# Attention, quantised gated feed-forward, state-space scan and top-two mixture of experts

A Trainium2 kernel in raw Bass, and a series of changes to it. Each change is traced through the code, then its result is given.

Five engine programs run side by side, ordered by counting semaphores. Attention makes 8 passes of 16 steps: the tensor engine writes scores to PSUM banks 4 to 6, the scalar engine exponentiates them into eight `prob` slots, and `products` accumulates into bank 7. After each half pass the scalar engine copies bank 7 into `o_sb`, and the sync engine stores it to `o_dram`, from which `num` and `den` are loaded later. The last stage loops over pairs of experts, 8 steps per trip: `first_product` fills banks 0 to 3, Gelu fills one of two `act_t` slots, `second_product` fills bank 4 or 5, and the vector engine adds that bank into `x`. In the passing kernel `s_o` and `s_o_out` start primed, by the memset of bank 7 and by `act.sem_inc`.

## The inputs

The reference program's inputs, by name, type and shape:

~~~text
L0_attn_x: float32 [2, 1024, 128]
L0_attn_Wq: float32 [128, 128]
L0_attn_bq: float32 [128]
L0_attn_Wk: float32 [128, 128]
L0_attn_bk: float32 [128]
L0_attn_Wv: float32 [128, 128]
L0_attn_bv: float32 [128]
L0_attn_Wo: float32 [128, 128]
L0_attn_bo: float32 [128]
L0_ffn_w_gate: float32 [352, 128]
L0_ffn_w_up: float32 [352, 128]
L0_ffn_w_down: float32 [128, 352]
L1_attn_log_A: float32 [128, 32]
L1_attn_B_w: float32 [32, 128]
L1_attn_B_b: float32 [32]
L1_attn_C_w: float32 [32, 128]
L1_attn_C_b: float32 [32]
L1_attn_D_skip: float32 [128]
L1_attn_dt_w: float32 [128, 128]
L1_attn_dt_b: float32 [128]
L1_ffn_gate_w: float32 [128, 8]
L1_ffn_w1: float32 [8, 128, 512]
L1_ffn_b1: float32 [8, 512]
L1_ffn_w2: float32 [8, 512, 128]
L1_ffn_b2: float32 [8, 128]
~~~

## The kernel

This version passes the check below. Parts that the changes do not touch are left out, as marked.

~~~python
from contextlib import ExitStack
import numpy as np
import concourse.bass as bass
from concourse import mybir
F32 = mybir.dt.float32
BF16 = mybir.dt.bfloat16
U32 = mybir.dt.uint32
ALU = mybir.AluOpType
ACT = mybir.ActivationFunctionType
AX = mybir.AxisListType
P = 128
BATCH = 2
SEQ = 1024
TOKENS = BATCH * SEQ
D = 128
TILES = TOKENS // P
BANK = 512
CHUNKS = TOKENS // BANK
EPS = 1e-5
HEADS = 16
HD = D // HEADS
QUAD = 4
PASSES = BATCH * HEADS // QUAD
QC = QUAD * HD
KT = SEQ // P
PARTS = 3
PROD = PARTS * PARTS * HD
ROWS = 96
ATT_SCALE = 1.0 / float(np.sqrt(np.float32(HD)))
VW = 16
STEPS = 2 * KT
MAX_TILES = [0, 0, 3, 2, 2, 3, 2, 2, 3, 2, 2, 3, 2, 2, 2, 2]
MIDS = [0.25, 0.75, 1.25, 1.75, 2.5, 3.5, 5.0]
JUMPS = [0.5, 0.5, 0.5, 0.5, 1.0, 1.0, 2.0]
FFN = 352
QB = 16
NSTATE = 32
EXPERTS = 8
HIDDEN = 512
HT = HIDDEN // P
WF = 6 * D + FFN
QMAX = 4 * FFN
def build_kernel(nc, i, out):
    ctx = ExitStack()
    def sb(name, shape, dt=F32, stack=ctx):
        return stack.enter_context(nc.sbuf_tensor(name, shape, dt))
    def sem(name):
        return ctx.enter_context(nc.semaphore(name))
    with ctx:
        ps = ctx.enter_context(nc.psum_tensor("ps", [P, 8, BANK], F32))
# ... lines 51 to 67 left out
        wgate = sb("wgate", [P, EXPERTS])
        b1r = sb("b1r", [EXPERTS * HT, P])
        b2 = sb("b2", [EXPERTS, D])
        tri = sb("tri", [P, EXPERTS, EXPERTS])
        ssm_t = sb("ssm_t", [P, 3, D])
        b1t = sb("b1t", [P, (EXPERTS + 2) * HT])
        b1_now = sb("b1_now", [P, 2, HT])
        phase = ExitStack()
        def sb(name, shape, dt=F32):
            return phase.enter_context(nc.sbuf_tensor(name, shape, dt))
# ... lines 78 to 88 left out
        parts = sb("parts", [P, 2, PARTS, BANK], BF16)
        v = sb("v", [P, PASSES, KT, QC])
        qs = [sb(f"qs{n}", [ROWS, 2, QUAD, BANK], BF16) for n in range(2)]
        ks = [sb(f"ks{n}", [ROWS, 2, QUAD, BANK], BF16) for n in range(2)]
        vq = [sb(f"vq{n}", [P, KT, QUAD, VW]) for n in range(2)]
        zrow = sb("zrow", [2, 2 * QUAD * BANK], BF16)
        prob = sb("prob", [P, 8, BANK])
        nmax = sb("nmax", [P, 2, 16])
# ... lines 97 to 124 left out
        w1 = sb("w1", [P, 2, HIDDEN])
        w2 = sb("w2", [P, 2, HT, D])
        act_t = sb("act_t", [P, 2, HT, BANK])
        lg = sb("lg", [P, TILES, EXPERTS])
        gt = sb("gt", [P, TILES, EXPERTS, EXPERTS])
# ... lines 130 to 136 left out
        q_dram = nc.dram_tensor("q_dram", (PASSES, PARTS, 2, QC, BANK), BF16, kind="Internal").ap()
        k_dram = nc.dram_tensor("k_dram", (PASSES, PARTS, 2, QC, BANK), BF16, kind="Internal").ap()
        o_dram = nc.dram_tensor("o_dram", (2, PASSES, QC, SEQ), F32, kind="Internal").ap()
# ... lines 140 to 168 left out
        s_st = sem("s_st")
        s_exp = sem("s_exp")
        s_pv = sem("s_pv")
        s_o = sem("s_o")
        s_o_out = [sem(f"s_o_out{n}") for n in range(2)]
        s_vq = sem("s_vq")
        s_od = sem("s_od")
# ... lines 176 to 227 left out
        s_l1 = sem("s_l1")
        s_gelu = sem("s_gelu")
        s_l2 = sem("s_l2")
        s_moe = sem("s_moe")
        s_acc = sem("s_acc")
        s_mstep = sem("s_mstep")
        block = ctx.enter_context(nc.Block())
        count = {"dve": 0, "pool": 0}
        def dve_step(ins):
            count["dve"] += 1
            ins.then_inc(s_v1, 1)
            nc.vector.wait_ge(s_v1, count["dve"])
        def pool_step(ins):
            count["pool"] += 1
            ins.then_inc(s_p1, 1)
            nc.gpsimd.wait_ge(s_p1, count["pool"])
        def bc(ap2, n):
            return ap2.unsqueeze(2).to_broadcast([ap2.shape[0], ap2.shape[1], n])
        def norm_dve_a(k, h):
            a, b = h * TILES // 2, (h + 1) * TILES // 2
            dve_step(nc.vector.tensor_reduce(stat[:, 0, a:b], x[:, a:b, :], AX.X, ALU.add))
            dve_step(nc.vector.tensor_scalar(stat[:, 1, a:b], stat[:, 0, a:b], 1.0 / D, None, ALU.mult))
            if k:
                nc.vector.wait_ge(s_turned, 4 * k)
            nc.vector.tensor_tensor(xc[:, a:b, :], x[:, a:b, :], bc(stat[:, 1, a:b], D),
                                    ALU.subtract).then_inc(s_centred, 1)
        def norm_dve_b(k, h):
            a, b = h * TILES // 2, (h + 1) * TILES // 2
            u = 2 * k + h
            nc.vector.wait_ge(s_squared, u + 1)
            nc.vector.tensor_reduce(stat[:, 2, a:b], sq[:, a:b, :], AX.X, ALU.add).then_inc(s_var, 1)
            nc.vector.wait_ge(s_rstd, u + 1)
            nc.vector.wait_ge(s_centred, u + 1)
            nc.vector.tensor_tensor(xc[:, a:b, :], xc[:, a:b, :], bc(stat[:, 3, a:b], D),
                                    ALU.mult).then_inc(s_normed, 1)
        def norm_act(k, h):
            a, b = h * TILES // 2, (h + 1) * TILES // 2
            u = 2 * k + h
            nc.scalar.wait_ge(s_centred, u + 1)
            if k:
                nc.scalar.wait_ge(s_var, u - 1)
            if k == 2:
                nc.scalar.wait_ge(s_turned, 8)
            nc.scalar.activation(sq[:, a:b, :], xc[:, a:b, :], ACT.Square).then_inc(s_squared, 1)
        def norm_pool(k, h):
            a, b = h * TILES // 2, (h + 1) * TILES // 2
            u = 2 * k + h
            nc.gpsimd.wait_ge(s_var, u + 1)
            if k:
                nc.gpsimd.wait_ge(s_normed, u - 1)
            pool_step(nc.gpsimd.tensor_scalar(stat[:, 3, a:b], stat[:, 2, a:b], 1.0 / D, EPS, ALU.mult, ALU.add))
            nc.gpsimd.tensor_tensor(stat[:, 3, a:b], stat[:, 3, a:b], expo[:, a:b], ALU.pow).then_inc(s_rstd, 1)
        def turn_pe(k, g):
            if k == 1:
                nc.tensor.wait_ge(s_quant, 1 + g // 2 + 1)
            else:
                nc.tensor.wait_ge(s_normed, 2 * k + g // 2 + 1)
            if k:
                nc.tensor.wait_ge(s_xt, 4 * (k - 1) + g + 1)
            for j in range(4):
                mm = nc.tensor.transpose(ps[:, g, j * P:(j + 1) * P], (sq if k == 1 else xc)[:, 4 * g + j, :], ident[:])
            mm.then_inc(s_turned, 1)
        def turn_act(k, g):
            nc.scalar.wait_ge(s_turned, 4 * k + g + 1)
            if k == 1:
                nc.scalar.wait_ge(s_v_ps, 4)
            if k == 2:
                nc.scalar.wait_ge(s_gu, TILES)
            if k == 3:
                nc.scalar.wait_ge(s_skip, BATCH)
            nc.scalar.activation(xt[:, g * BANK:(g + 1) * BANK], ps[:, g, :], ACT.Copy).then_inc(s_xt, 1)
# ... lines 299 to 313 left out
        def quant_act(n, w):
            nc.scalar.wait_ge(s_qx, n + 1)
            if n >= 2:
                nc.scalar.wait_ge(s_quant, n - 1)
            nc.scalar.activation(fa[:, n % 2, 0:w], fx[:, n % 2, 0:w], ACT.Abs).then_inc(s_qa, 1)
            nc.scalar.activation(fs[:, n % 2, 0:w], fx[:, n % 2, 0:w], ACT.Sign).then_inc(s_qa, 1)
# ... lines 320 to 340 left out
        N_CONST = 6 + 4 + 2
        N_W34 = 3 + 16 + 6
        @block.sync
        def _(sp):
# ... lines 345 to 379 left out
            for u in range(2 * CHUNKS):
                c, kind = divmod(u, 2)
                sp.wait_ge(s_part3, u + 1)
                dst = (q_dram, k_dram)[kind]
                for g in range(QUAD):
                    sp.dma_start(dst[4 * (c // 2) + g, :, c % 2].rearrange("n p t -> p n t"),
                                 parts[QC * g:QC * g + QC, u % 2]).then_inc(s_parts_out[u % 2], 16)
            def load(it, p):
                for a in range(PARTS):
                    for b in range(PARTS):
                        r = HD * (PARTS * a + b)
                        for s, src, n in ((qs, q_dram, a), (ks, k_dram, b)):
                            sp.dma_start(s[p][r:r + HD], src[bass.ds(it, 1), n].rearrange(
                                "o f (h d) t -> d (o f h) t", d=HD)).then_inc(s_qk, 16)
                sp.dma_start(qs[p][PROD:PROD + 2], zrow[:].rearrange("p (f h t) -> p f h t", f=2, h=QUAD)).then_inc(s_qk, 16)
            def store_maxima(it, p, half):
                sp.wait_ge(s_nmax, 2 * it + half + 1)
                for n in range(2):
                    for z in range(4):
                        sp.dma_start(
                            qs[p][PROD + n:PROD + n + 1, half].rearrange("p h (q t) -> p (h q) t", t=P)[:, :, 32 * z:32 * z + 32],
                            nmax_t[32 * z + 16 * n:32 * z + 16 * n + 16, half, :]).then_inc(s_nrow[half], 16)
            def store_out(it, half):
                sp.wait_ge(s_o, 2 * it + half + 2)
                for n in range(2):
                    for h in range(QUAD):
                        sp.dma_start(o_dram[n, bass.ds(it, 1), HD * h:HD * h + HD, half * BANK:(half + 1) * BANK].rearrange("o d t -> (o d) t"),
                                     o_sb[32 * h + HD * n:32 * h + HD * n + HD, half, :]).then_inc(s_o_out[half], 16)
            sp.wait_ge(s_parts_out[0], 16 * QUAD * CHUNKS)
            sp.wait_ge(s_parts_out[1], 16 * QUAD * CHUNKS)
            sp.wait_ge(s_set, 2)
            load(0, 0)
            load(1, 1)
            store_maxima(0, 0, 0)
            store_maxima(0, 0, 1)
            def one_pass(it, p, more, more2):
                if more:
                    store_maxima(it + 1, 1 - p, 0)
                store_out(it, 0)
                if more2:
                    sp.wait_ge(s_pv, STEPS * (it + 1))
                    load(it + 2, p)
                store_out(it, 1)
                if more:
                    store_maxima(it + 1, 1 - p, 1)
            with sp.Fori(0, PASSES // 2 - 1) as r:
                one_pass(2 * r, 0, True, True)
                one_pass(2 * r + 1, 1, True, True)
            one_pass(PASSES - 2, 0, True, False)
            one_pass(PASSES - 1, 1, False, False)
            for h in range(2):
                sp.wait_ge(s_o_out[h], 16 * (2 * QUAD * PASSES + 1))
            for b in range(BATCH):
                sp.dma_start(num[:, b * SEQ:(b + 1) * SEQ], o_dram[0, 4 * b:4 * b + 4].rearrange("q c t -> (q c) t")).then_inc(s_od, 16)
                if b:
                    sp.wait_ge(s_att, 1)
                sp.dma_start(den[:], o_dram[1, 4 * b:4 * b + 4].rearrange("q c t -> (q c) t")).then_inc(s_od, 16)
                sp.wait_ge(s_od, 32 * (b + 1))
            def load_expert(e, p):
                sp.dma_start(w1[:, p], i["L1_ffn_w1"][bass.ds(e, 1)].rearrange("o c h -> c (o h)")).then_inc(s_w12[p], 16)
                sp.dma_start(w2[:, p], i["L1_ffn_w2"][bass.ds(e, 1)].rearrange("o (t p) c -> p (o t) c", p=P)).then_inc(s_w12[p], 16)
            sp.wait_ge(s_skip, BATCH)
            sp.wait_ge(s_yt, 4)
            load_expert(0, 0)
            load_expert(1, 1)
            with sp.Fori(1, EXPERTS // 2) as r:
                for p in range(2):
                    sp.wait_ge(s_l2, CHUNKS * (2 * r + p - 1))
                    load_expert(2 * r + p, p)
            sp.wait_ge(s_moe, EXPERTS * CHUNKS)
            ov = out.rearrange("b (t p) c -> p (b t) c", p=P)
            sp.dma_start(ov, x[:]).then_inc(s_out, 16)
            sp.wait_ge(s_out, 16)
        @block.gpsimd
        def _(pool):
            pool_step(nc.gpsimd.memset(expo[:], -0.5))
            for h in range(2):
                norm_pool(0, h)
            pool.wait_ge(s_rstd, 2)
            pool_step(nc.gpsimd.memset(zrow[:], 0.0))
            for n in range(2):
                pool_step(nc.gpsimd.memset(qs[n][64:ROWS], 0.0))
                pool_step(nc.gpsimd.memset(ks[n][64:ROWS], 1.0))
            for n in range(2):
                nc.gpsimd.memset(vq[n][:], 1.0).then_inc(s_set, 1)
                pool.wait_ge(s_set, n + 1)
            for u in range(2 * CHUNKS):
                b = u % 2
                pool.wait_ge(s_part1, u + 1)
                nc.gpsimd.tensor_tensor(rest[:, b], rot[:, b, 2], parts[:, b, 0], ALU.subtract).then_inc(s_rest, 1)
                pool.wait_ge(s_rest, u + 1)
                pool.wait_ge(s_part2, u + 1)
                nc.gpsimd.tensor_tensor(parts[:, b, 2], rest[:, b], parts[:, b, 1], ALU.subtract).then_inc(s_part3, 1)
            def values(it, p):
                nc.gpsimd.tensor_copy(vq[p][:, :, :, 0:HD], v[:, bass.ds(it, 1)].rearrange(
                    "p o k (h d) -> p (o k) h d", d=HD)).then_inc(s_vq, 1)
            pool.wait_ge(s_v, 4)
            values(0, 0)
            values(1, 1)
            with pool.Fori(1, PASSES // 2) as r:
                for p in range(2):
                    pool.wait_ge(s_pv, STEPS * (2 * r + p - 1))
                    values(2 * r + p, p)
            norm_pool(1, 0)
            norm_pool(1, 1)
            norm_pool(2, 0)
            norm_pool(2, 1)
            def outflow(b, n, slot):
                m = NSTATE * b + n
                pool.wait_ge(s_scan, m + 1)
                pool.wait_ge(s_cs, m + 1)
                if not (isinstance(m, int) and m < 2):
                    pool.wait_ge(s_y3, m - 1)
                nc.gpsimd.tensor_tensor(hc[:, slot], hst[:, slot], cbr[:, slot], ALU.mult).then_inc(s_hc, 1)
            for b in range(BATCH):
                if b == 0:
                    outflow(0, 0, 0)
                    outflow(0, 1, 1)
                with pool.Fori(1 - b, NSTATE // 2) as k:
                    outflow(b, 2 * k, 0)
                    outflow(b, 2 * k + 1, 1)
            norm_pool(3, 0)
            norm_pool(3, 1)
        @block.scalar
        def _(act):
            for h in range(2):
                norm_act(0, h)
            act.wait_ge(s_wt_ps, 1)
            nc.scalar.activation(wt[:, 0:4, :], ps[:, 4, :], ACT.Copy).then_inc(s_wt, 1)
            nc.scalar.activation(wt[:, 4:6, :], ps[:, 5, 0:2 * D], ACT.Copy).then_inc(s_wt, 1)
            nc.scalar.activation(bsw[:], ps[:, 5, 2 * D:2 * D + 2], ACT.Copy).then_inc(s_wt, 1)
            for g in range(4):
                turn_act(0, g)
            for u in range(2 * CHUNKS):
                b = u % 2
                act.wait_ge(s_rope, u + 1)
                if u >= 2:
                    act.wait_ge(s_parts_out[b], 16 * QUAD * (u // 2))
                nc.scalar.activation(parts[:, b, 0], rot[:, b, 2], ACT.Copy).then_inc(s_part1, 1)
                act.wait_ge(s_rest, u + 1)
                nc.scalar.activation(parts[:, b, 1], rest[:, b], ACT.Copy).then_inc(s_part2, 1)
            def one_pass(it, first):
                for s in range(STEPS):
                    for j in range(4):
                        n = 4 * s + j
                        if j == 0 and s >= 2:
                            act.wait_ge(s_pv, STEPS * it + s - 1)
                        act.wait_ge(s_st, 4 * STEPS * it + n + 1)
                        nc.scalar.activation(prob[:, n % 8], ps[:, 4 + (first + n) % 3], ACT.Exp,
                                             scale=ATT_SCALE).then_inc(s_exp, 1)
                    if s == KT:
                        evacuate(it, 0)
                evacuate(it, 1)
            def evacuate(it, half):
                act.wait_ge(s_pv, STEPS * it + KT * (half + 1))
                act.wait_ge(s_o_out[half], 16 * (2 * QUAD * it + 1))
                nc.scalar.activation(o_sb[:, half], ps[:, 7], ACT.Copy).then_inc(s_o, 1)
            for half in range(2):
                act.sem_inc(s_o_out[half], 16)
            with act.Fori(0, PASSES // 2 - 1) as r:
                one_pass(2 * r, 0)
                one_pass(2 * r + 1, 4 * STEPS)
            one_pass(PASSES - 2, 0)
            one_pass(PASSES - 1, 4 * STEPS)
            norm_act(1, 0)
            norm_act(1, 1)
            quant_act(0, WF)
            quant_act(1, TOKENS // 2)
            act.wait_ge(s_wft_ps, 1)
            nc.scalar.activation(wgu_t[:], ps[:, 4:6, 0:FFN], ACT.Copy).then_inc(s_wft, 1)
            nc.scalar.activation(wd_t[:, 0:2], ps[:, 6, 0:2 * D].rearrange("p (t c) -> p t c", c=D), ACT.Copy).then_inc(s_wft, 1)
            nc.scalar.activation(wd_t[0:FFN - 2 * P, 2], ps[0:FFN - 2 * P, 6, 2 * D:3 * D], ACT.Copy).then_inc(s_wft, 1)
            turn_act(1, 0)
            turn_act(1, 1)
            quant_act(2, TOKENS // 2)
            turn_act(1, 2)
            turn_act(1, 3)
            def turned_hidden(g):
                for j in range(3):
                    rows = min(P, FFN - j * P)
                    act.wait_ge(s_ht_ps, 3 * g + j + 1)
                    if g:
                        act.wait_ge(s_down, g)
                    nc.scalar.activation(hid_t[0:rows, j], ps[0:rows, 4 + j], ACT.Copy).then_inc(s_ht, 1)
# ... lines 564 to 574 left out
            nc.scalar.activation(ssm_t[:], ps[:, 4, 0:3 * D].rearrange("p (t c) -> p t c", c=D), ACT.Copy).then_inc(s_dtw, 1)
            nc.scalar.activation(b1t[:, 0:EXPERTS * HT], ps[:, 4, 3 * D:3 * D + EXPERTS * HT], ACT.Copy).then_inc(s_dtw, 1)
            nc.scalar.activation(sel_b[:], sel[:], ACT.Copy).then_inc(s_selb, 1)
            norm_act(2, 0)
# ... lines 579 to 600 left out
            def factors(b, n, slot):
                m = NSTATE * b + n
                if not (isinstance(m, int) and m < 2):
                    act.wait_ge(s_scan, m - 1)
                act.wait_ge(s_a, 2)
                nc.scalar.activation(abar[:, slot], dt[:, b * SEQ:(b + 1) * SEQ], ACT.Exp,
                                     scale=a_neg[:, bass.ds(n, 1)]).then_inc(s_abar, 1)
                act.wait_ge(s_cb, m + 1)
                if not (isinstance(m, int) and m < 2):
                    act.wait_ge(s_hc, m - 1)
                nc.scalar.activation(cbr[:, slot], ps[:, 4:6], ACT.Copy).then_inc(s_cs, 1)
            act.wait_ge(s_a, 2)
            act.wait_ge(s_dt, 2 * BATCH)
            for b in range(BATCH):
                if b == 0:
                    factors(0, 0, 0)
                    factors(0, 1, 1)
                with act.Fori(1 - b, NSTATE // 2) as k:
                    factors(b, 2 * k, 0)
                    factors(b, 2 * k + 1, 1)
            norm_act(3, 0)
            norm_act(3, 1)
            for g in range(4):
                turn_act(3, g)
            act.wait_ge(s_diff, 1)
            nc.scalar.activation(top[:, 3], top[:, 2], ACT.Exp).then_inc(s_ediff, 1)
            act.wait_ge(s_combt_ps, 1)
            nc.scalar.activation(comb_t[:].rearrange("e (g t) -> e g t", t=BANK), ps[0:EXPERTS, 0:4], ACT.Copy).then_inc(s_combt, 1)
            with act.Fori(0, EXPERTS // 2) as k:
                for u in range(2 * CHUNKS):
                    m = 2 * CHUNKS * k + u
                    if u >= 2:
                        act.wait_ge(s_l2, m - 1)
                    if u % CHUNKS == 0:
                        act.wait_ge(s_b1_now, 2 * k + u // CHUNKS + 1)
                    for h in range(HT):
                        act.wait_ge(s_l1, HT * m + h + 1)
                        nc.scalar.activation(act_t[:, u % 2, h], ps[:, h], ACT.Gelu,
                                             bias=b1_now[:, u // CHUNKS, h:h + 1]).then_inc(s_gelu, 1)
                act.wait_ge(s_l2, 2 * CHUNKS * (k + 1))
        @block.vector
        def _(dve):
            nc.vector.memset(ps[:, 7], 0.0).then_inc(s_o, 1)
            nc.vector.memset(wf[:], 0.0).then_inc(s_wfz, 1)
            dve_step(nc.vector.memset(b1t[:, EXPERTS * HT:], 0.0))
            for h in range(2):
                dve.wait_ge(s_x[h], 16)
                norm_dve_a(0, h)
            for h in range(2):
                norm_dve_b(0, h)
            dve.wait_ge(s_const, 16 * N_CONST)
            dve.wait_ge(s_wt, 3)
            for u in range(2 * CHUNKS):
                c, kind = divmod(u, 2)
                b = u % 2
                t0 = (c % 2) * BANK
                dve.wait_ge(s_proj, u + 1)
                if u >= 2:
                    dve.wait_ge(s_rest, u - 1)
                nc.vector.scalar_tensor_tensor(rot[:, b, 0], ps[:, 4 + 2 * b], bqk[:, kind:kind + 1],
                                               cos[:, t0:t0 + BANK], ALU.add, ALU.mult)
                ins = nc.vector.scalar_tensor_tensor(rot[:, b, 1], ps[:, 5 + 2 * b], bsw[:, kind:kind + 1],
                                                     sin[:, t0:t0 + BANK], ALU.add, ALU.mult)
                ins.then_inc(s_rope_read, 1)
                dve.wait_ge(s_rope_read, u + 1)
# ... lines 666 to 674 left out
            def maxima(it):
                for half in range(2):
                    for n in range(16):
                        t = 16 * half + n
                        dve.wait_ge(s_score, 32 * it + t + 1)
                        nc.vector.tensor_reduce(nmax[:, half, n:n + 1], ps[:, 2 * (t % 2):2 * (t % 2) + 2, :],
                                                AX.XY, ALU.max, negate=True).then_inc(s_max, 1)
                    w = 2 * (2 * it + half)
                    dve.wait_ge(s_max, 32 * it + 16 * half + 16)
                    nc.vector.tensor_copy(nmax_p[:, 0:16], nmax[:, half]).then_inc(s_mstep, 1)
                    dve.wait_ge(s_mstep, w + 1)
                    nc.vector.tensor_tensor(nmax_p[:, 16:32], nmax[:, half], nmax_p[:, 0:16], ALU.subtract).then_inc(s_mstep, 1)
                    dve.wait_ge(s_mstep, w + 2)
                    dve.wait_ge(s_nrow[half], 128 * it)
                    nc.vector.transpose(nmax_t[:, half, :], nmax_p[:]).then_inc(s_nmax, 1)
            maxima(0)
            with dve.Fori(1, PASSES) as it:
                maxima(it)
            for b in range(BATCH):
# ... lines 694 to 717 left out
            def hidden(g):
                for t in range(4 * g, 4 * g + 4):
                    dve.wait_ge(s_silu, t + 1)
                    if g >= 2:
                        dve.wait_ge(s_qx, 3 + g - 1)
                    nc.vector.tensor_tensor(hid[:, g % 2, (t % 4) * FFN:(t % 4 + 1) * FFN], silu[:, t % 2],
                                            ps[:, 2 * (t % 2) + 1, 0:FFN], ALU.mult).then_inc(s_hid, 1)
                quant_scale(3 + g, hid[:, g % 2], (s_hid, 4 * g + 4))
            def down(g):
                dve.wait_ge(s_down, g + 1)
                nc.vector.tensor_tensor(x[:, 4 * g:4 * g + 4, :], x[:, 4 * g:4 * g + 4, :],
                                        ps[:, 7].rearrange("p (t c) -> p t c", c=D), ALU.add).then_inc(s_res, 1)
            hidden(0)
            for g in range(4):
                if g < 3:
                    hidden(g + 1)
                quant_grid(3 + g, hid_q[:, g % 2], (s_ht_ps, 3 * (g - 1)) if g >= 2 else None)
                if g:
                    down(g - 1)
# ... lines 737 to 761 left out
            def inflow(b, n, slot):
                m = NSTATE * b + n
                dve.wait_ge(s_bb, m + 1)
                if not (isinstance(m, int) and m < 2):
                    dve.wait_ge(s_scan, m - 1)
                nc.vector.tensor_tensor(dbx[:, slot].rearrange("p (k t) -> p k t", k=2),
                                        dtx[:, b * SEQ:(b + 1) * SEQ].rearrange("p (k t) -> p k t", k=2),
                                        ps[:, 2 * slot:2 * slot + 2], ALU.mult).then_inc(s_dbx, 1)
            def scan(b, n, slot):
                m = NSTATE * b + n
                dve.wait_ge(s_dbx, m + 1)
                dve.wait_ge(s_abar, m + 1)
                if not (isinstance(m, int) and m < 2):
                    dve.wait_ge(s_hc, m - 1)
                nc.vector.tensor_tensor_scan(hst[:, slot], abar[:, slot], dbx[:, slot], 0.0, ALU.mult, ALU.add).then_inc(s_scan, 1)
            def scan_pair(b, k):
                inflow(b, 2 * k + 1, 1)
                scan(b, 2 * k, 0)
                inflow(b, 2 * k + 2, 0)
                scan(b, 2 * k + 1, 1)
# ... lines 782 to 823 left out
            dve_step(nc.vector.tensor_scalar(top[:, 4], top[:, 3], 1.0, None, ALU.add))
            dve_step(nc.vector.reciprocal(top[:, 4], top[:, 4]))
            dve_step(nc.vector.tensor_tensor(top[:, 5], top[:, 3], top[:, 4], ALU.mult))
            for n in range(2):
                ins = nc.vector.tensor_tensor(is01[:, n], is01[:, n], bc(top[:, 4 + n], EXPERTS), ALU.mult)
            dve_step(ins)
            nc.vector.tensor_tensor(comb[:], is01[:, 0], is01[:, 1], ALU.add).then_inc(s_comb, 1)
            for g in range(4):
                dve.wait_ge(s_b2, g + 1)
                nc.vector.tensor_tensor(x[:, 4 * g:4 * g + 4, :], x[:, 4 * g:4 * g + 4, :],
                                        ps[:, 4 + g].rearrange("p (t c) -> p t c", c=D), ALU.add).then_inc(s_acc, 1)
            dve.wait_ge(s_acc, 4)
            dve.wait_ge(s_comb, 1)
            def next_bias(e, p):
                nc.vector.tensor_scalar(b1_now[:, p], b1t[:, bass.ds(HT * e, HT)], 1.0, None, ALU.mult).then_inc(s_b1_now, 1)
            dve.wait_ge(s_dtw, 2)
            next_bias(0, 0)
            next_bias(1, 1)
            with dve.Fori(0, EXPERTS // 2) as k:
                for u in range(2 * CHUNKS):
                    m = 2 * CHUNKS * k + u
                    dve.wait_ge(s_l2, m + 1)
                    if u:
                        dve.wait_ge(s_moe, m)
                    if u % CHUNKS == CHUNKS - 1:
                        dve.wait_ge(s_gelu, HT * m + HT)
                        next_bias(2 * k + 2 + u // CHUNKS, u // CHUNKS)
                    for j in range(4):
                        t = 4 * (u % CHUNKS) + j
                        ins = nc.vector.scalar_tensor_tensor(x[:, t, :], ps[:, 4 + u % 2, j * D:(j + 1) * D],
                                                             comb[:, t, bass.ds(2 * k + u // CHUNKS, 1)], x[:, t, :],
                                                             ALU.mult, ALU.add)
                    ins.then_inc(s_moe, 1)
                dve.wait_ge(s_moe, 2 * CHUNKS * (k + 1))
        @block.tensor
        def _(pe):
            pe.wait_ge(s_const, 16 * N_CONST)
            for n, (w, perm) in enumerate(((0, ident), (0, swap), (1, ident), (1, swap), (2, ident), (3, ident))):
                nc.tensor.matmul(ps[:, 4 + n // 4, (n % 4) * D:(n % 4 + 1) * D], w4[:, w, :], perm[:],
                                 start=True, stop=True, is_transpose=True)
            nc.tensor.matmul(ps[:, 5, 2 * D:2 * D + 2], swap[:], bqk[:], start=True, stop=True).then_inc(s_wt_ps, 1)
            for g in range(4):
                turn_pe(0, g)
            pe.wait_ge(s_wt, 3)
            for u in range(2 * CHUNKS):
                c, kind = divmod(u, 2)
                pe.wait_ge(s_xt, c + 1)
                if u >= 2:
                    pe.wait_ge(s_rope_read, u - 1)
                for n in range(2):
                    mm = nc.tensor.matmul(ps[:, 4 + 2 * (u % 2) + n], wt[:, 2 * kind + n, :],
                                          xt[:, c * BANK:(c + 1) * BANK], start=True, stop=True)
                mm.then_inc(s_proj, 1)
            for g in range(4):
                pe.wait_ge(s_xt, 4)
                for j in range(4):
                    t = 4 * g + j
                    mm = nc.tensor.matmul(ps[:, g, j * P:(j + 1) * P], xt[:, t * P:(t + 1) * P], wt[:, 4, :],
                                          start=True, stop=True)
                mm.then_inc(s_v_ps, 1)
            def score_half(it, p, t, kk):
                half, h, q = t // 16, t % 16 // 4, t % 4
                if kk == 0 and not (isinstance(it, int) and it == 0 and t < 2):
                    pe.wait_ge(s_max, 32 * it + t - 1)
                mm = nc.tensor.matmul(ps[:, 2 * (t % 2) + kk], qs[p][:, half, h, q * P:(q + 1) * P],
                                      ks[p][:, kk, h, :], start=True, stop=True)
                if kk == 1:
                    mm.then_inc(s_score, 1)
            def one_pass(it, p, first, more):
                todo = []
                for s in range(STEPS):
                    half, kt = divmod(s, KT)
                    if kt == 0:
                        pe.wait_ge(s_nrow[half], 128 * (it + 1))
                    if more and s == 2:
                        pe.wait_ge(s_qk, LOADS * (it + 2))
                    t0 = sum(MAX_TILES[:s])
                    todo = [(t, kk) for t in range(t0, t0 + MAX_TILES[s]) for kk in range(2)] if more else []
                    for j in range(QUAD):
                        n = 4 * s + j
                        if n >= 3:
                            pe.wait_ge(s_exp, 4 * STEPS * it + n - 2)
                        nc.tensor.matmul(ps[:, 4 + (first + n) % 3], ks[p][:, kt // 4, j, kt % 4 * P:(kt % 4 + 1) * P],
                                         qs[p][:, half, j, :], start=True, stop=True).then_inc(s_st, 1)
                        for t, kk in todo[len(todo) * j // 4:len(todo) * (j + 1) // 4]:
                            score_half(it + 1, 1 - p, t, kk)
                    if s >= 1:
                        products(it, p, s - 1)
                products(it, p, STEPS - 1)
            def products(it, p, s):
                half, kt = divmod(s, KT)
                if s == 0:
                    pe.wait_ge(s_vq, it + 1)
                if kt == 0:
                    pe.wait_ge(s_o, 2 * it + half + 1)
                pe.wait_ge(s_exp, 4 * STEPS * it + 4 * s + 4)
                for j in range(QUAD):
                    mm = nc.tensor.matmul(ps[32 * j:32 * j + VW, 7], vq[p][:, kt, j, :], prob[:, (4 * s + j) % 8],
                                          start=(kt == 0), stop=(kt == KT - 1))
                mm.then_inc(s_pv, 1)
            LOADS = 16 * (2 * PARTS * PARTS + 1)
            pe.wait_ge(s_qk, 2 * LOADS)
            pe.wait_ge(s_v, 4)
            for t in range(32):
                score_half(0, 0, t, 0)
                score_half(0, 0, t, 1)
            with pe.Fori(0, PASSES // 2 - 1) as r:
                one_pass(2 * r, 0, 0, True)
                one_pass(2 * r + 1, 1, 4 * STEPS, True)
            one_pass(PASSES - 2, 0, 0, True)
            one_pass(PASSES - 1, 1, 4 * STEPS, False)
            for g in range(4):
                pe.wait_ge(s_att, g // 2 + 1)
                for j in range(4):
                    t = 4 * g + j
                    mm = nc.tensor.matmul(ps[:, g, j * P:(j + 1) * P], num[:, t * P:(t + 1) * P], wt[:, 5, :],
                                          start=True, stop=True)
                mm.then_inc(s_y, 1)
            pe.wait_ge(s_quant, 1)
            pe.wait_ge(s_exp, 4 * STEPS * PASSES)
            for n in range(2):
                for j in range(3):
# ... lines 946 to 955 left out
            def gate_up(g):
                for t in range(4 * g, 4 * g + 4):
                    pe.wait_ge(s_xt, 4 + (4 if t < 2 else g + 1))
                    if t >= 2:
                        pe.wait_ge(s_hid, t - 1)
                    for n in range(2):
                        mm = nc.tensor.matmul(ps[:, 2 * (t % 2) + n, 0:FFN], xt[:, t * P:(t + 1) * P], wgu_t[:, n, :],
                                              start=True, stop=True)
                    mm.then_inc(s_gu, 1)
# ... lines 965 to 989 left out
            for n in range(2):
                nc.tensor.transpose(ps[:, 4, (n + 1) * D:(n + 2) * D], wbc[:, n], ident[:])
            nc.tensor.transpose(ps[:, 4, 3 * D:3 * D + EXPERTS * HT], b1r[:],
                                ident[0:EXPERTS * HT, 0:EXPERTS * HT]).then_inc(s_dtw_ps, 1)
            for g in range(4):
                turn_pe(2, g)
# ... lines 996 to 1004 left out
            def rows(b, n, slot):
                m = NSTATE * b + n
                first = isinstance(m, int) and m < 2
                pick = sel_b[:, bass.ds(n, 1)].to_broadcast([P, P])
                if not first:
# ... lines 1010 to 1013 left out
                mm.then_inc(s_bb, 1)
                if not (isinstance(m, int) and m < 1):
                    pe.wait_ge(s_cs, m)
                for k in range(2):
# ... lines 1018 to 1020 left out
            def total(b, n, slot):
                m = NSTATE * b + n
                first = isinstance(n, int) and n == 0
                last = isinstance(n, int) and n == NSTATE - 1
                pe.wait_ge(s_hc, m + 1)
                if first:
                    pe.wait_ge(s_skip, b)
                for k in range(2):
                    mm = nc.tensor.matmul(ps[:, 6 + k], ident[:], hc[:, slot, k * BANK:(k + 1) * BANK], start=first, stop=last)
                mm.then_inc(s_y3, 1)
# ... lines 1031 to 1057 left out
            for t in range(TILES):
                pe.wait_ge(s_xt, 12 + t // 4 + 1)
                mm = nc.tensor.matmul(ps[:, 4, t * EXPERTS:(t + 1) * EXPERTS], xt[:, t * P:(t + 1) * P], wgate[:],
                                      start=True, stop=True)
            mm.then_inc(s_lgps, 1)
            pe.wait_ge(s_comb, 1)
            for t in range(TILES):
                mm = nc.tensor.transpose(ps[0:EXPERTS, t // 4, (t % 4) * P:(t % 4 + 1) * P], comb[:, t, :], ident[:])
            mm.then_inc(s_combt_ps, 1)
            pe.wait_ge(s_combt, 1)
            for t in range(TILES):
                mm = nc.tensor.matmul(ps[:, 4 + t // 4, (t % 4) * D:(t % 4 + 1) * D], comb_t[:, t * P:(t + 1) * P], b2[:],
                                      start=True, stop=True)
                if t % 4 == 3:
                    mm.then_inc(s_b2, 1)
            pe.wait_ge(s_acc, 4)
            def first_product(k, u):
                m = 2 * CHUNKS * k + u
                c, e = u % CHUNKS, u // CHUNKS
                if c == 0:
                    pe.wait_ge(s_w12[e], 32 * (k + 1))
                for h in range(HT):
                    if u:
                        pe.wait_ge(s_gelu, HT * m + h - 3)
                    nc.tensor.matmul(ps[:, h], w1[:, e, h * P:(h + 1) * P], xt[:, c * BANK:(c + 1) * BANK],
                                     start=True, stop=True).then_inc(s_l1, 1)
            def second_product(k, u):
                m = 2 * CHUNKS * k + u
                pe.wait_ge(s_gelu, HT * m + HT)
                if u:
                    pe.wait_ge(s_moe, m if u == 1 else m - 1)
                for j in range(4):
                    for h in range(HT):
                        mm = nc.tensor.matmul(ps[:, 4 + u % 2, j * D:(j + 1) * D], act_t[:, u % 2, h, j * P:(j + 1) * P],
                                              w2[:, u // CHUNKS, h], start=(h == 0), stop=(h == HT - 1))
                mm.then_inc(s_l2, 1)
            with pe.Fori(0, EXPERTS // 2) as k:
                first_product(k, 0)
                for u in range(1, 2 * CHUNKS):
                    first_product(k, u)
                    second_product(k, u - 1)
                second_product(k, 2 * CHUNKS - 1)
                pe.wait_ge(s_moe, 2 * CHUNKS * (k + 1) - 1)
def constants():
    f32 = np.float32
    inv = f32(1.0) / np.power(f32(10000.0), np.arange(0, HD, 2, dtype=f32) / f32(HD)).astype(f32)
    ang = (np.arange(SEQ, dtype=f32)[:, None] * inv[None, :]).astype(f32).astype(np.float64)
    ang = np.concatenate([ang, ang], axis=-1).T
    sign = np.where(np.arange(HD) % 2 == 0, -1.0, 1.0)[:, None]
    swap = np.zeros((P, P), f32)
    swap[np.arange(P), np.arange(P) ^ 1] = 1
    sel = np.zeros((P, NSTATE), f32)
    for part in (0, 64, 96):
        sel[part + np.arange(NSTATE), np.arange(NSTATE)] = 1
    tri = np.tril(np.ones((EXPERTS, EXPERTS), f32), -1)
    return {
        "ident": np.eye(P, dtype=f32),
        "swap": swap,
        "sel": sel,
        "tri": np.broadcast_to(tri, (P, EXPERTS, EXPERTS)).copy(),
        "cos": np.tile(np.cos(ang), (HEADS, 1)).astype(f32),
        "sin": np.tile(np.sin(ang) * sign, (HEADS, 1)).astype(f32),
    }
def kernel(**inputs):
    import concourse.bacc as bacc
# ... lines 1123 to 1125 left out
    for name, a in {**inputs, **constants()}.items():
        a = np.ascontiguousarray(a)
        arrays["in_" + name] = a
        aps[name] = nc.dram_tensor("in_" + name, a.shape, mybir.dt.from_np(a.dtype), kind="ExternalInput").ap()
    out = nc.dram_tensor("out_x", (BATCH, SEQ, D), F32, kind="ExternalOutput").ap()
# ... lines 1131 to 1134 left out
~~~

## The check

Each version is built for the chip and then run in the instruction-level simulator with its race detector on. The run must end, and the outputs must be finite and agree with the reference within bounds. A version can fail by a data race (a PSUM bank conflict among them), a semaphore race, a deadlock, NaN or inf, wrong values, a read of memory that it has not written, or a refusal by the build. The simulator fills memory that was never written with NaN and refuses most reads of bytes that still belong to an earlier tile.

## Change 1, to the kernel above

~~~diff
--- before.py
+++ after.py
@@ -400,7 +400,7 @@
                             qs[p][PROD + n:PROD + n + 1, half].rearrange("p h (q t) -> p (h q) t", t=P)[:, :, 32 * z:32 * z + 32],
                             nmax_t[32 * z + 16 * n:32 * z + 16 * n + 16, half, :]).then_inc(s_nrow[half], 16)
             def store_out(it, half):
-                sp.wait_ge(s_o, 2 * it + half + 2)
+                sp.wait_ge(s_o, 2 * it + half + 1)
                 for n in range(2):
                     for h in range(QUAD):
                         sp.dma_start(o_dram[n, bass.ds(it, 1), HD * h:HD * h + HD, half * BANK:(half + 1) * BANK].rearrange("o d t -> (o d) t"),
@@ -428,7 +428,7 @@
             one_pass(PASSES - 2, 0, True, False)
             one_pass(PASSES - 1, 1, False, False)
             for h in range(2):
-                sp.wait_ge(s_o_out[h], 16 * (2 * QUAD * PASSES + 1))
+                sp.wait_ge(s_o_out[h], 16 * 2 * QUAD * PASSES)
             for b in range(BATCH):
                 sp.dma_start(num[:, b * SEQ:(b + 1) * SEQ], o_dram[0, 4 * b:4 * b + 4].rearrange("q c t -> (q c) t")).then_inc(s_od, 16)
                 if b:
@@ -522,8 +522,11 @@
                 for s in range(STEPS):
                     for j in range(4):
                         n = 4 * s + j
-                        if j == 0 and s >= 2:
-                            act.wait_ge(s_pv, STEPS * it + s - 1)
+                        if j == 0:
+                            if s == 0:
+                                act.wait_ge(s_pv, STEPS * it)
+                            elif s >= 2:
+                                act.wait_ge(s_pv, STEPS * it + s - 1)
                         act.wait_ge(s_st, 4 * STEPS * it + n + 1)
                         nc.scalar.activation(prob[:, n % 8], ps[:, 4 + (first + n) % 3], ACT.Exp,
                                              scale=ATT_SCALE).then_inc(s_exp, 1)
@@ -532,10 +535,8 @@
                 evacuate(it, 1)
             def evacuate(it, half):
                 act.wait_ge(s_pv, STEPS * it + KT * (half + 1))
-                act.wait_ge(s_o_out[half], 16 * (2 * QUAD * it + 1))
+                act.wait_ge(s_o_out[half], 16 * 2 * QUAD * it)
                 nc.scalar.activation(o_sb[:, half], ps[:, 7], ACT.Copy).then_inc(s_o, 1)
-            for half in range(2):
-                act.sem_inc(s_o_out[half], 16)
             with act.Fori(0, PASSES // 2 - 1) as r:
                 one_pass(2 * r, 0)
                 one_pass(2 * r + 1, 4 * STEPS)
@@ -629,18 +630,16 @@
             with act.Fori(0, EXPERTS // 2) as k:
                 for u in range(2 * CHUNKS):
                     m = 2 * CHUNKS * k + u
-                    if u >= 2:
-                        act.wait_ge(s_l2, m - 1)
+                    act.wait_ge(s_l2, m if u == 0 else m - 1)
                     if u % CHUNKS == 0:
                         act.wait_ge(s_b1_now, 2 * k + u // CHUNKS + 1)
                     for h in range(HT):
                         act.wait_ge(s_l1, HT * m + h + 1)
                         nc.scalar.activation(act_t[:, u % 2, h], ps[:, h], ACT.Gelu,
                                              bias=b1_now[:, u // CHUNKS, h:h + 1]).then_inc(s_gelu, 1)
-                act.wait_ge(s_l2, 2 * CHUNKS * (k + 1))
         @block.vector
         def _(dve):
-            nc.vector.memset(ps[:, 7], 0.0).then_inc(s_o, 1)
+            nc.vector.memset(ps[:, 7], 0.0)
             nc.vector.memset(wf[:], 0.0).then_inc(s_wfz, 1)
             dve_step(nc.vector.memset(b1t[:, EXPERTS * HT:], 0.0))
             for h in range(2):
@@ -843,8 +842,7 @@
                 for u in range(2 * CHUNKS):
                     m = 2 * CHUNKS * k + u
                     dve.wait_ge(s_l2, m + 1)
-                    if u:
-                        dve.wait_ge(s_moe, m)
+                    dve.wait_ge(s_moe, m)
                     if u % CHUNKS == CHUNKS - 1:
                         dve.wait_ge(s_gelu, HT * m + HT)
                         next_bias(2 * k + 2 + u // CHUNKS, u // CHUNKS)
@@ -854,7 +852,6 @@
                                                              comb[:, t, bass.ds(2 * k + u // CHUNKS, 1)], x[:, t, :],
                                                              ALU.mult, ALU.add)
                     ins.then_inc(s_moe, 1)
-                dve.wait_ge(s_moe, 2 * CHUNKS * (k + 1))
         @block.tensor
         def _(pe):
             pe.wait_ge(s_const, 16 * N_CONST)
@@ -893,6 +890,8 @@
                 todo = []
                 for s in range(STEPS):
                     half, kt = divmod(s, KT)
+                    if s == 0:
+                        pe.wait_ge(s_exp, 4 * STEPS * it)
                     if kt == 0:
                         pe.wait_ge(s_nrow[half], 128 * (it + 1))
                     if more and s == 2:
@@ -915,7 +914,7 @@
                 if s == 0:
                     pe.wait_ge(s_vq, it + 1)
                 if kt == 0:
-                    pe.wait_ge(s_o, 2 * it + half + 1)
+                    pe.wait_ge(s_o, 2 * it + half)
                 pe.wait_ge(s_exp, 4 * STEPS * it + 4 * s + 4)
                 for j in range(QUAD):
                     mm = nc.tensor.matmul(ps[32 * j:32 * j + VW, 7], vq[p][:, kt, j, :], prob[:, (4 * s + j) % 8],
@@ -1077,15 +1076,13 @@
                 if c == 0:
                     pe.wait_ge(s_w12[e], 32 * (k + 1))
                 for h in range(HT):
-                    if u:
-                        pe.wait_ge(s_gelu, HT * m + h - 3)
+                    pe.wait_ge(s_gelu, HT * m if u == 0 else HT * m + h - 3)
                     nc.tensor.matmul(ps[:, h], w1[:, e, h * P:(h + 1) * P], xt[:, c * BANK:(c + 1) * BANK],
                                      start=True, stop=True).then_inc(s_l1, 1)
             def second_product(k, u):
                 m = 2 * CHUNKS * k + u
                 pe.wait_ge(s_gelu, HT * m + HT)
-                if u:
-                    pe.wait_ge(s_moe, m if u == 1 else m - 1)
+                pe.wait_ge(s_moe, m if u == 0 else m - 1)
                 for j in range(4):
                     for h in range(HT):
                         mm = nc.tensor.matmul(ps[:, 4 + u % 2, j * D:(j + 1) * D], act_t[:, u % 2, h, j * P:(j + 1) * P],
@@ -1097,7 +1094,6 @@
                     first_product(k, u)
                     second_product(k, u - 1)
                 second_product(k, 2 * CHUNKS - 1)
-                pe.wait_ge(s_moe, 2 * CHUNKS * (k + 1) - 1)
 def constants():
     f32 = np.float32
     inv = f32(1.0) / np.power(f32(10000.0), np.arange(0, HD, 2, dtype=f32) / f32(HD)).astype(f32)
~~~

The change removes the priming increments of `s_o` and `s_o_out`, lowers the waits that counted them, and moves the expert loop's end waits to its first steps, adding pass-start waits in attention. Two things are to be checked: whether every `s_o` and `s_o_out` threshold matches the evacuation or store it guards, and whether the first step of each iteration waits for the last users of its buffers.

`evacuate(it, half)` adds 1 to `s_o`, which brings it to `2 * it + half + 1`, the value `store_out` asks for. `products` at `kt == 0` asks for `2 * it + half`, the evacuation before. Its first wait is for 0. By then `score_half` has waited for `s_max` up to 30, raised on the FIFO vector queue after bank 7's memset and its last `s_rope_read` wait. Each pass stores 8 DMAs of 16 per half, so `s_o_out[half]` is 128 per pass: `16 * 2 * QUAD * it`, and 1024 finally. All thresholds match.

At `s == 0`, `s_pv` of 16 per earlier pass means every `prob` slot has been read, and `s_exp` of 64 per earlier pass means banks 4 to 6 have been read.

In expert trip k, `m` is 8k at `u == 0`. `s_gelu` at 32k frees banks 0 to 3. `s_moe` at 8k, asked for at `u == 0` and `u == 1`, frees banks 4 and 5. `s_l2` at 8k frees both `act_t` slots, and the vector engine's `s_moe` at 8k finishes all earlier updates of `x`. Each count is met by the trip before.

Verdict: it passes the check.

Result: the version passed the check.

## Change 2, to the kernel above

~~~diff
--- before.py
+++ after.py
@@ -428,7 +428,7 @@
             one_pass(PASSES - 2, 0, True, False)
             one_pass(PASSES - 1, 1, False, False)
             for h in range(2):
-                sp.wait_ge(s_o_out[h], 16 * (2 * QUAD * PASSES + 1))
+                sp.wait_ge(s_o_out[h], 16 * 2 * QUAD * PASSES)
             for b in range(BATCH):
                 sp.dma_start(num[:, b * SEQ:(b + 1) * SEQ], o_dram[0, 4 * b:4 * b + 4].rearrange("q c t -> (q c) t")).then_inc(s_od, 16)
                 if b:
~~~

The change lowers the sync engine's wait on each `s_o_out[h]` before the `o_dram` loads by 16, to `16 * 2 * QUAD * PASSES`. Two things are to be checked: whether `s_o_out[h]`, counting the scalar engine's `sem_inc`, reaches that value only after every store of its half has landed, and whether the loads into `num` and `den` read only `o_dram` bytes already written.

`act.sem_inc(s_o_out[half], 16)` puts 16 into each semaphore before the passes. Each `store_out` then issues `2 * QUAD` = 8 DMAs of 16, 128 per pass. After seven passes the count is 16 + 896 = 912, and the eight stores of the last pass carry it to 1040. The new wait asks for `16 * 2 * QUAD * PASSES` = 1024, which is 112 above 912. Seven of the eight stores supply that.

Which seven is not fixed. The Trainium skill's DMA page states that completion is not FIFO per issuing engine and that only the full count shows that all data has landed. The wait can be met by the first seven stores, or by the last seven with the first still in flight: a semaphore race at this wait.

The loads do not remove it. For `b` = 1, `num` reads `o_dram[0, 4 * b:4 * b + 4]`, passes 4 to 7, and after the two `s_o_out` waits the only wait before it is `s_od` at 32, which counts loads. The two `s_o_out` waits alone do not show that every store of pass 7 has landed.

Verdict: it fails with a semaphore race.

Result: the version failed with a semaphore race.

~~~text
SemaphoreRace: SP (I-554) waits for semaphore $136 s_o_out0 >= 1024, which can be met by SP (I-536) (incremented it to 928), SP (I-537) (incremented it to 944), SP (I-538) (incremented it to 960), SP (I-539) (incremented it to 976), SP (I-540) (incremented it to 992), SP (I-541) (incremented it to 1008), SP (I-542) (incremented it to 1024) and also by SP (I-537) (incremented it to 944), SP (I-538) (incremented it to 960), SP (I-539) (incremented it to 976), SP (I-540) (incremented it to 992), SP (I-541) (incremented it to 1008), SP (I-542) (incremented it to 1024), SP (I-543) (incremented it to 1040): on hardware the wait may pass after either.
~~~

## Change 3, to the kernel above

~~~diff
--- before.py
+++ after.py
@@ -1077,15 +1077,13 @@
                 if c == 0:
                     pe.wait_ge(s_w12[e], 32 * (k + 1))
                 for h in range(HT):
-                    if u:
-                        pe.wait_ge(s_gelu, HT * m + h - 3)
+                    pe.wait_ge(s_gelu, HT * m if u == 0 else HT * m + h - 3)
                     nc.tensor.matmul(ps[:, h], w1[:, e, h * P:(h + 1) * P], xt[:, c * BANK:(c + 1) * BANK],
                                      start=True, stop=True).then_inc(s_l1, 1)
             def second_product(k, u):
                 m = 2 * CHUNKS * k + u
                 pe.wait_ge(s_gelu, HT * m + HT)
-                if u:
-                    pe.wait_ge(s_moe, m if u == 1 else m - 1)
+                pe.wait_ge(s_moe, m if u == 0 else m - 1)
                 for j in range(4):
                     for h in range(HT):
                         mm = nc.tensor.matmul(ps[:, 4 + u % 2, j * D:(j + 1) * D], act_t[:, u % 2, h, j * P:(j + 1) * P],
@@ -1097,7 +1095,6 @@
                     first_product(k, u)
                     second_product(k, u - 1)
                 second_product(k, 2 * CHUNKS - 1)
-                pe.wait_ge(s_moe, 2 * CHUNKS * (k + 1) - 1)
 def constants():
     f32 = np.float32
     inv = f32(1.0) / np.power(f32(10000.0), np.arange(0, HD, 2, dtype=f32) / f32(HD)).astype(f32)
~~~

The change gives `first_product` and `second_product` waits at `u == 0`, lowers the `s_moe` threshold at `u == 1`, and removes the tensor engine's `s_moe` wait at the loop's end. Two things are to be checked: whether `second_product` overwrites banks 4 and 5 only after the vector engine has read them, and whether `first_product` at `u == 0` overwrites banks 0 to 3 only after their Gelu reads.

The vector engine adds 1 to `s_moe` after the four reads of bank `4 + u % 2` at step `m`. `second_product` at `m` reuses the bank read at `m - 2`, so it needs a count of `m - 1`. It asks for `m` at `u == 0` and `m - 1` elsewhere: 8k at both first steps of trip k. In trip 0 both are 0, and `pe.wait_ge(s_acc, 4)` stands before the loop for the earlier reads of these banks. The wait for 8k ends, because the vector step 8k - 1 needs its own earlier steps, `s_l2` at 8k, raised by the tensor engine's own `second_product(k - 1, 7)`, and `s_gelu` at 32k, for which that product has already waited. Banks 4 and 5 are overwritten after their reads.

Gelu adds 1 to `s_gelu` per bank, four per step. At `u == 0` the wait is `HT * m` = 32k, so every Gelu of earlier steps has read banks 0 to 3. At later steps `HT * m + h - 3` equals `HT * (m - 1) + h + 1`, the previous read of bank `h`. In trip 0 `pe.wait_ge(s_combt, 1)` covers the copy out of these banks. Both reuses stay ordered.

Verdict: it passes the check.

Result: the version passed the check.

## Change 4, on top of change 1

~~~diff
--- before.py
+++ after.py
@@ -428,7 +428,7 @@
             one_pass(PASSES - 2, 0, True, False)
             one_pass(PASSES - 1, 1, False, False)
             for h in range(2):
-                sp.wait_ge(s_o_out[h], 16 * 2 * QUAD * PASSES)
+                sp.wait_ge(s_o_out[h], 16 * (2 * QUAD * PASSES + 1))
             for b in range(BATCH):
                 sp.dma_start(num[:, b * SEQ:(b + 1) * SEQ], o_dram[0, 4 * b:4 * b + 4].rearrange("q c t -> (q c) t")).then_inc(s_od, 16)
                 if b:
~~~

The change raises the sync engine's wait on each `s_o_out[h]` before the `o_dram` loads by 16, to `16 * (2 * QUAD * PASSES + 1)`. Two things are to be checked: whether the increments of `s_o_out[h]` over all passes add up to that value, and whether the thresholds of `evacuate` on `s_o_out[half]` count from the same starting value as this wait.

Each `store_out(it, half)` issues one DMA for each of 2 values of `n` and 4 of `h`, and each adds 16 to `s_o_out[half]`: 128 per pass. Over 8 passes that is 1024. The version it starts from has no `act.sem_inc(s_o_out[half], 16)` before the passes, so the count starts from 0. The wait now asks for `16 * (2 * QUAD * PASSES + 1)` = 1040, 16 more than the stores give.

`evacuate` waits for `16 * 2 * QUAD * it`: 0 in the first pass and 896 in the last. Those thresholds count from 0, so all passes run, all 64 stores of each half land, and the semaphore rests at 1024. The new wait alone counts from 16.

The sync engine issued every one of those stores before this wait and stands at `s_o_out[0]`. The loads into `num` and `den` come after it on the same queue, so `s_od` gets no increment. The expert loads and the store of `x` to `out` lie further on and are never issued. The run cannot end: it is a deadlock.

Verdict: it deadlocks.

Result: the version deadlocked.

~~~text
DeadlockException: Deadlock detected!
simulate(): machine quiescent with 45 timeline(s) still parked — deadlock:
  core 0 I-1779: parked on SemWait { wait: SyncWait { sync_type: semaphore, id: 103, ant_name: Some("s_centred"), wait_mode: sem_ge_imm, wait_value: Some(3), wait_reg: None }, receive_overhead_ns: 4 }
  core 0 I-2611: parked on SemWait { wait: SyncWait { sync_type: semaphore, id: 139, ant_name: Some("s_od"), wait_mode: sem_ge_imm, wait_value: Some(32), wait_reg: None }, receive_overhead_ns: 7 }
  core 0 I-2613: parked on DeviceAcquire { device: Engine { engine: DVE, component: WAIT_STAGE }, role: OTHER, parts: DeviceParts { mask: 65535, mode: 0 } }
  core 0 I-2615: parked on DeviceAcquire { device: Engine { engine: DVE, component: WAIT_STAGE }, role: OTHER, parts: DeviceParts { mask: 65535, mode: 0 } }
[cut]
~~~

## Change 5, to the kernel above

~~~diff
--- before.py
+++ after.py
@@ -629,18 +629,16 @@
             with act.Fori(0, EXPERTS // 2) as k:
                 for u in range(2 * CHUNKS):
                     m = 2 * CHUNKS * k + u
-                    if u >= 2:
-                        act.wait_ge(s_l2, m - 1)
+                    act.wait_ge(s_l2, m if u == 0 else m - 1)
                     if u % CHUNKS == 0:
                         act.wait_ge(s_b1_now, 2 * k + u // CHUNKS + 1)
                     for h in range(HT):
                         act.wait_ge(s_l1, HT * m + h + 1)
                         nc.scalar.activation(act_t[:, u % 2, h], ps[:, h], ACT.Gelu,
                                              bias=b1_now[:, u // CHUNKS, h:h + 1]).then_inc(s_gelu, 1)
-                act.wait_ge(s_l2, 2 * CHUNKS * (k + 1))
         @block.vector
         def _(dve):
-            nc.vector.memset(ps[:, 7], 0.0).then_inc(s_o, 1)
+            nc.vector.memset(ps[:, 7], 0.0)
             nc.vector.memset(wf[:], 0.0).then_inc(s_wfz, 1)
             dve_step(nc.vector.memset(b1t[:, EXPERTS * HT:], 0.0))
             for h in range(2):
~~~

The change makes the scalar engine wait on `s_l2` at every expert step instead of at the loop's end, and drops the `s_o` increment from the vector engine's memset of `ps[:, 7]`. Two things are to be checked: whether each Gelu overwrites an `act_t` slot only after `second_product` has read it, and whether the `s_o` thresholds in `products` and `store_out` can be reached by the remaining increments.

`act_t[:, u % 2]` is written by Gelu at step `m` and was last read by the `second_product` of step `m - 2`, which raises `s_l2` to `m - 1`. The new wait asks for `m` at `u == 0` and `m - 1` elsewhere, so it is 8k for both slots at the start of trip k. The tensor engine reaches 8k in `second_product(k - 1, 7)`, with Gelus already done. This place holds.

`s_o` has lost its first increment, while the thresholds still count it. `products(0, 0, 0)` waits for `2 * it + half + 1` = 1 before its matmuls. The first remaining increment is `evacuate(0, 0)`, which the scalar engine reaches after step 8 and which needs `s_pv` at 8.

The tensor engine calls `products` for step 0 at the end of its step 1 and stops there with `s_pv` at 0. The scalar engine finishes the 8 exponentials of steps 0 and 1, then at step 2 waits for `s_pv` at `STEPS * it + s - 1` = 1. Tensor waits for scalar's evacuation and scalar for tensor's first product: a deadlock.

Verdict: it deadlocks.

Result: the version deadlocked.

~~~text
DeadlockException: Deadlock detected!
simulate(): machine quiescent with 6 timeline(s) still parked — deadlock:
  Core 0: ACT waits for PE, PE waits for ACT.
  The program has branches, so an instruction said to be still to come may never run.
  Core 0: ACT is stuck at I-894 (RegisterAlu, just before kernel.py:528): s_pv (Sem134) is 0 and must be >= 1. PE I-3708 (Matmult, kernel.py:919) would add 1, but comes 4 instructions after I-3704, where PE is stuck; 63 more instructions would add to it.
  Core 0: PE is stuck at I-3704 (EventSemaphore, just before kernel.py:919): s_o (Sem135) is 0 and must be >= 1. ACT I-1033 (Activation, kernel.py:536) would add 1, but comes 64 instructions after I-894, where ACT is stuck; 7 more instructions would add to it.
[cut]
~~~
